# A change to a kernel

A Trainium2 kernel in raw Bass. Each change is traced through the code before it is run; then its result is given, and at the end why.

## The inputs

From the reference program:

~~~python
kernel_name = 'mk_seq_preln_d1_jaxref_r8_5138e8'
_drawn_inputs = setup_inputs
def setup_inputs(seed: int=0):
    np.random.seed(seed)
    _w = jnp.asarray
    def _L0_attn_setup():
        import jax, jax.numpy as jnp
        import numpy as np
        D_MODEL = 128
        NUM_HEADS = 16
        D_H = D_MODEL // NUM_HEADS
        BATCH, SEQ = (4, 256)
        key = jax.random.key(seed)
        kx, kq, kk, kv, ko = jax.random.split(key, 5)
        sigma = (2.0 / (D_MODEL + D_MODEL)) ** 0.5
        def trunc(k):
            return jax.random.truncated_normal(k, -3.0, 3.0, (D_MODEL, D_MODEL), dtype=jnp.float32) * sigma
        return {'x': jax.random.normal(kx, (BATCH, SEQ, D_MODEL), dtype=jnp.float32), 'Wq': trunc(kq), 'Wk': trunc(kk), 'Wv': trunc(kv), 'Wo': trunc(ko)}
    _L0_attn_in = _L0_attn_setup()
    def _L0_ffn_setup():
        import jax, jax.numpy as jnp
        import numpy as np
        BLOCK = 16
        _GRID = jnp.array([0.0, 0.5, 1.0, 1.5, 2.0, 3.0, 4.0, 6.0], dtype=jnp.float32)
        _MID = jnp.array([0.25, 0.75, 1.25, 1.75, 2.5, 3.5, 5.0], dtype=jnp.float32)
        def fp4_quant_dequant(x):
            shape = x.shape
            xb = x.reshape(shape[:-1] + (shape[-1] // BLOCK, BLOCK))
            scale = jnp.max(jnp.abs(xb), axis=-1, keepdims=True) / 6.0
            scale = jnp.maximum(scale, jnp.float32(1e-12))
            xn = xb / scale
            idx = jnp.searchsorted(_MID, jnp.abs(xn))
            q = _GRID[idx] * jnp.sign(xn) * scale
            return q.reshape(shape)
        def fp4_linear(x, w):
            xq = fp4_quant_dequant(x)
            wq = fp4_quant_dequant(w)
            return jnp.einsum('bsk,nk->bsn', xq, wq)
        key = jax.random.key(seed)
        k1, k2, k3, k4 = jax.random.split(key, 4)
        H, I = (128, 352)
        x = jax.random.normal(k1, (4, 512, H), dtype=jnp.float32)
        w_gate = jax.random.normal(k2, (I, H), dtype=jnp.float32) * 0.02
        w_up = jax.random.normal(k3, (I, H), dtype=jnp.float32) * 0.02
        w_down = jax.random.normal(k4, (H, I), dtype=jnp.float32) * 0.02
        return {'x': x, 'w_gate': w_gate, 'w_up': w_up, 'w_down': w_down}
    _L0_ffn_in = _L0_ffn_setup()
    _d = {'L0_attn_x': _L0_attn_in['x'], 'L0_attn_Wq': _L0_attn_in['Wq'], 'L0_attn_Wk': _L0_attn_in['Wk'], 'L0_attn_Wv': _L0_attn_in['Wv'], 'L0_attn_Wo': _L0_attn_in['Wo'], 'L0_ffn_w_gate': _L0_ffn_in['w_gate'], 'L0_ffn_w_up': _L0_ffn_in['w_up'], 'L0_ffn_w_down': _L0_ffn_in['w_down']}
    _x0 = _d['L0_attn_x']
    _d['L0_attn_x'] = jax.random.normal(jax.random.fold_in(jax.random.key(seed), 1), (8, 512, 128), dtype=_x0.dtype)
    del _x0
    return _d
def setup_inputs(seed=0):
    import zlib
    import numpy as np
    out = dict(_drawn_inputs(seed))
    spreads = {}
    factors = {'L0_ffn_w_gate': 5.744, 'L0_ffn_w_up': 5.587, 'L0_ffn_w_down': 5.616}
    for name, (base, spread) in spreads.items():
        noise = np.random.default_rng([zlib.crc32(name.encode()), seed]).standard_normal(out[name].shape)
        drawn = base * np.exp(spread * noise) if base else spread * noise
        out[name] = jnp.asarray(drawn.astype(out[name].dtype))
    for name, factor in factors.items():
        out[name] = (out[name] * factor).astype(out[name].dtype)
    return out
~~~

## The kernel

This version passes the check below. Parts that the changes do not touch are left out, as marked.

~~~python
from contextlib import ExitStack
import concourse.bass as bass
from concourse import mybir
ALU = mybir.AluOpType
ACT = mybir.ActivationFunctionType
AX = mybir.AxisListType.X
F32 = mybir.dt.float32
BF16 = mybir.dt.bfloat16
I32 = mybir.dt.int32
P = 128
B = 8
S = 512
D = 128
H = 16
DH = D // H
NT = S // P
G = 4
NG = H // G
SCALE = float(DH) ** -0.5
EPS = 1e-5
MASKED = -1e30
TWO_ONES = 0x3F803F80
PAIRS = ((0, 1), (0, 0), (0, 2), (1, 0), (1, 1), (2, 0))
NR = DH * len(PAIRS)
NZ = 96
NS_ROWS = NZ + 2
SU = 11
TU = 10
RING = 3
F = 352
BLK = 16
FT = 3
FR = F - (FT - 1) * P
MAGIC = 1.5 * 2.0 ** 22
NUDGE = 1.0 + 2.0 ** -22
TINY = 1e-12
def slot_order(g, first, last):
    ahead = not (last and g >= NG - 2)
    behind = not (first and g == 0)
    m = {0: ["V", "xT", "Qp", "Kp", None, "Qm"], 1: ["A3T", "A3W", None, None, "Km", None]}.get(g, [None] * 6)
    if first and g == NG - 1:
        m = ["Wg", "Wu", "Wd", None, None, None]
    order = [("OE", 0), ("T", 0), ("S", 0), (m[0], 0), ("T", 1), ("turn", 0), ("T", 2), ("S", 1), ("sh", 0), (m[4], 0),
             ("T", 3), ("S", 2), ("LN1", 0), ("T", 4), (m[1], 0), ("T", 5), ("S", 3), ("LN1", 1), ("T", 6), ("T", 7),
             ("S", 4), ("PV", 0), ("WQ", 0), ("T", 8), ("S", 5), ("LN2", 0), ("T", 9), ("LNr", 0), (m[2], 0), ("S", 6), ("S", 7),
             ("LN2", 1), ("WQ", 1), ("PV", 1), (m[5], 0), ("PV", 3), ("S", 8), ("WQ", 2), (m[3], 0), ("PV", 2),
# ... lines 47 to 57 left out
    for step, k in order:
        if step is None:
            continue
        if step in ("FS", "FR", "FN", "FQ", "FP", "FX"):
# ... lines 62 to 79 left out
SHARED = ("sh", "V", "xT", "Qp", "Kp", "A3T", "A3W", "Wg", "Wu", "Wd")
def shared_list(first, last):
    return [(g, s) for g in range(NG) for s, _ in slot_order(g, first, last) if s in SHARED]
SHARED_BEFORE = 4
SHARED_FIRST = shared_list(True, False)
SHARED_MID = shared_list(False, False)
SHARED_LAST = shared_list(False, True)
def shared_no(b, g, step):
    if isinstance(b, int) and b == 0:
        return SHARED_BEFORE + SHARED_FIRST.index((g, step)) + 1
    start = SHARED_BEFORE + len(SHARED_FIRST)
    if isinstance(b, int) and b >= B:
        done = start + (B - 2) * len(SHARED_MID) + len(SHARED_LAST)
        return done + ["A3T", "A3W"].index(step) + 1
    steps = SHARED_LAST if isinstance(b, int) and b == B - 1 else SHARED_MID
    return (b - 1) * len(SHARED_MID) + (start + steps.index((g, step)) + 1)
def part_rows(side, part):
    c = [i for i, pair in enumerate(PAIRS) if pair[side] == part]
    step = c[1] - c[0] if len(c) > 1 else 1
    assert c == list(range(c[0], c[-1] + 1, step))
    return c[0], len(c), step
def s_unit(u):
    if u < 4:
        return 3, u, 1
    if u < 8:
        return 2, u - 4, 1
    if u < 10:
        return 1, 2 * (u - 8), 2
    return 0, 0, 4
def t_place(j, a):
    if j == 0:
        return a, 0
    if j == 1:
        return 4 + a, 0
    if j == 3:
        return 4 + a, S - P
    return 8 + a // 2, (a % 2) * (S // 2)
T_UNITS = [[(0, a)] for a in range(G)] + [[(1, a), (3, a)] for a in range(G)] + \
          [[(2, a), (2, a + 1)] for a in (0, 2)]
PV_LAST = 2
MASK_NO = {0: 1, 1: 2, 3: 3, 2: 4}
def layer(nc, x, w_attn, w_gate, w_up, w_down, out, scratch):
    ctx = ExitStack()
    with ctx:
        def sb(name, shape, dt=F32):
            return ctx.enter_context(nc.sbuf_tensor(name, shape, dt))
        def pb(name, shape, dt=F32):
            return ctx.enter_context(nc.psum_tensor(name, shape, dt))
        def sem(name):
            return ctx.enter_context(nc.semaphore(name))
        xs = sb("xs", [P, (B + 1) * NT, D])
        wa = sb("wa", [P, 4, D])
        ident = sb("ident", [P, P])
        identb = sb("identb", [P, P], BF16)
        maskb = sb("maskb", [P, P], BF16)
        power = sb("power", [P, NT])
        stats = sb("stats", [P, NT, 6])
        mv = sb("mv", [P, NT, 2])
        veps = sb("veps", [P, NT])
        rstd = sb("rstd", [P, NT])
        shifted = sb("shifted", [P, NT])
        xn = sb("xn", [P, NT, D])
        xnT = sb("xnT", [P, S])
        parts = sb("parts", [P, 2, 3, S], BF16)
        rest = sb("rest", [P, 2, S])
        qk = sb("qk", [P, 2, H, S], BF16)
        nmax = sb("nmax", [P, NT, G])
        shift = sb("shift", [P, NT, 2, G], BF16)
        shrow = sb("shrow", [2 * G, S], BF16)
        vaug = sb("vaug", [P, NT, H, 32])
        pt = sb("pt", [P, 2, 10, S])
        ots = sb("ots", [P, S])
        rden = sb("rden", [P, NT, G])
        on = sb("on", [P, NT, D])
        onT = sb("onT", [P, S])
        wraw = sb("wraw", [P, 2 * FT * P + F])
        wtmp = sb("wtmp", [P, 3, 2 * FT * P + F])
        wgT = sb("wgT", [P, F])
        wuT = sb("wuT", [P, F])
        wdT = sb("wdT", [P, FT, D])
        xq = sb("xq", [P, NT * D])
        xqT = sb("xqT", [P, S])
        sg = sb("sg", [P, 2, F])
        hh = sb("hh", [P, NT * F])
        hq = sb("hq", [P, NT * F])
        hqT = sb("hqT", [P, 2, FT * P])
        amax = sb("amax", [P, NT * F // BLK])
        scl = sb("scl", [P, NT * F // BLK])
        inv = sb("inv", [P, NT * F // BLK])
        amaxx = sb("amaxx", [P, NT * D // BLK])
        sclx = sb("sclx", [P, NT * D // BLK])
        invx = sb("invx", [P, NT * D // BLK])
        ptf = pt[:, :, :, :].rearrange("p a k n -> p (a k n)")
        NH = NT * F
        hv, hc, ht = ptf[:, 0:NH], ptf[:, NH:2 * NH], ptf[:, 2 * NH:3 * NH]
        xv, xc, xt_ = (wtmp[:, i, 0:S] for i in range(3))
        ring = [pb(f"ring{i}", [P, S]) for i in range(2 * RING)]
        st, sm = ring[:RING], ring[RING:]
        ot = pb("ot", [P, S])
        sh = pb("sh", [P, S])
        shb = sh[:, :].bitcast(BF16)
        x0_loaded, xr_loaded, w_loaded, fw_loaded = sem("x0_loaded"), sem("xr_loaded"), sem("w_loaded"), sem("fw_loaded")
        first_stack = sem("first_stack")
        zeroed, tail_zeroed, stack_zeroed, consts = sem("zeroed"), sem("tail_zeroed"), sem("stack_zeroed"), sem("consts")
        ln_stats, ln_aggr, eps_added, rstd_ready = sem("ln_stats"), sem("ln_aggr"), sem("eps_added"), sem("rstd_ready")
        xn_ready = sem("xn_ready")
# ... lines 186 to 189 left out
        shift_loaded = [sem(f"shift_loaded{g}") for g in range(NG)]
        sm_full, sm_reduced = sem("sm_full"), sem("sm_reduced")
        st_full, exp_done = sem("st_full"), sem("exp_done")
        shift_hi, shift_ready = sem("shift_hi"), sem("shift_ready")
        mask_done, pv_done, ot_drained = sem("mask_done"), sem("pv_done"), sem("ot_drained")
        ot_turned, rden_ready, on_ready = sem("ot_turned"), sem("rden_ready"), sem("on_ready")
        w_quant = sem("w_quant")
        y_ready = sem("y_ready")
        passed_vector, passed_pool, passed_sync = sem("passed_vector"), sem("passed_pool"), sem("passed_sync")
        passed_pe, passed_act = sem("passed_pe"), sem("passed_act")
        block = ctx.enter_context(nc.Block())
        xv_dram = x.rearrange("b (t p) d -> p (b t) d", p=P)
        out_v = out.rearrange("b (t p) d -> p b t d", p=P)
        def rows(engine, body):
            body(0, True, False)
            with engine.Fori(1, B - 1) as b:
                body(b, False, False)
            body(B - 1, False, True)
        def wait_apart(engine, semaphore, value, passed):
            engine.wait_ge(semaphore, value)
            if not isinstance(value, int):
                engine.sem_inc(passed, 1)
        def bits(ap):
            return ap.bitcast(I32)
        def blocks(ap):
            return ap.rearrange("p (k e) -> p k e", e=BLK)
        def spread(ap, n):
            return ap[:, 0:n // BLK].unsqueeze(2).to_broadcast([P, n // BLK, BLK])
        def quantise_step(eng, i, src, n, am, sc, iv, v, c, t, dst):
            k = n // BLK
            am, sc, iv = am[:, 0:k], sc[:, 0:k], iv[:, 0:k]
            if i == 0:
                return eng.tensor_reduce(am, blocks(src), AX, ALU.max, apply_absolute_value=True)
            if i == 1:
                return eng.tensor_scalar(sc, am, 1.0 / 6.0, TINY, ALU.mult, ALU.max)
            if i == 2:
                return eng.tensor_scalar(am, sc, NUDGE, None, ALU.mult)
            if i == 3:
                return eng.reciprocal(iv, am)
            if i == 4:
                return eng.tensor_tensor(blocks(v), blocks(src), spread(iv, n), ALU.mult)
            if i == 5:
                return eng.tensor_scalar(bits(c), bits(v), 0x7F800000, None, ALU.bitwise_and)
            if i == 6:
                return eng.tensor_scalar(c, c, 1.0, MAGIC, ALU.max, ALU.mult)
            if i == 7:
                return eng.tensor_tensor(t, v, c, ALU.add)
            if i == 8:
                return eng.tensor_tensor(v, t, c, ALU.subtract)
            return eng.tensor_tensor(blocks(dst), blocks(v), spread(sc, n), ALU.mult)
        gate_bank, up_bank, h_bank = ring[0:2], ring[2:4], ring[4:6]
        f_stats, f_aggr, f_eps, f_pow = sem("f_stats"), sem("f_aggr"), sem("f_eps"), sem("f_pow")
# ... lines 242 to 247 left out
        HARGS = (hh[:, :], NH, amax, scl, inv, hv, hc, ht, hq[:, :])
        XARGS = (xn[:, :, :].rearrange("p t d -> p (t d)"), S, amaxx, sclx, invx, xv, xc, xt_, xq[:, :])
        def x_stats(dve, nb):
            for t in range(NT):
                last = nc.vector.bn_stats(stats[:, t, :], xs[:, NT * nb + t, :])
            last.then_inc(f_stats, 1)
            wait_apart(dve, f_stats, nb + 1, passed_vector)
            for t in range(NT):
                last = nc.vector.bn_aggr(mv[:, t, :], stats[:, t, :])
            last.then_inc(f_aggr, 1)
        def x_norm(act, nb):
            act.wait_ge(f_rstd, nb + 1)
            if not (isinstance(nb, int) and nb == 0):
                wait_apart(act, x_quant, nb * 7 - 2, passed_act)
            for t in range(NT):
                last = nc.scalar.activation(xn[:, t, :], xs[:, bass.ds(NT * nb + t, 1), :].rearrange("p o d -> p (o d)"), ACT.Identity,
                                            bias=shifted[:, t:t + 1], scale=rstd[:, t:t + 1])
            last.then_inc(f_norm, 1)
        def x_step(dve, nb, i):
            if i == 0:
                dve.wait_ge(f_norm, nb + 1)
            else:
                dve.wait_ge(x_quant, nb * 7 + i)
            quantise_step(nc.vector, i, *XARGS).then_inc(x_quant, 1)
        def x_scaled(dve, nb):
            dve.wait_ge(x_rounding, nb * 2 + 2)
            if not (isinstance(nb, int) and nb == 0):
                dve.wait_ge(xqT_full, nb)
            quantise_step(nc.vector, 9, *XARGS).then_inc(xq_ready, 1)
        def x_rstd(pool, n):
            wait_apart(pool, f_aggr, n + 1, passed_pool)
            nc.gpsimd.tensor_scalar(veps[:, :], mv[:, :, 1], EPS, None, ALU.add).then_inc(f_eps, 1)
            wait_apart(pool, f_eps, n + 1, passed_pool)
            nc.gpsimd.tensor_tensor(rstd[:, :], veps[:, :], power[:, :], ALU.pow).then_inc(f_pow, 1)
            wait_apart(pool, f_pow, 2 * n + 1, passed_pool)
            nc.gpsimd.tensor_tensor(shifted[:, :], mv[:, :, 0], rstd[:, :], ALU.mult).then_inc(f_pow, 1)
            wait_apart(pool, f_pow, 2 * n + 2, passed_pool)
            nc.gpsimd.tensor_scalar(shifted[:, :], shifted[:, :], -1.0, None, ALU.mult).then_inc(f_rstd, 1)
        def round_x(pool, nb):
            pool.wait_ge(x_quant, nb * 7 + 7)
            quantise_step(nc.gpsimd, 7, *XARGS).then_inc(x_rounding, 1)
            pool.wait_ge(x_rounding, nb * 2 + 1)
            quantise_step(nc.gpsimd, 8, *XARGS).then_inc(x_rounding, 1)
        ATTENTION_USES = shared_no(B, 0, "A3W")
        def turned_x(act, nb):
            act.wait_ge(xqT_full, nb + 1)
            if not (isinstance(nb, int) and nb == 0):
                act.wait_ge(gate_full, nb * NT)
            nc.scalar.activation(xqT[:, :], sh[:, :], ACT.Copy).then_inc(xqT_ready, 1)
        def turn_x(pe, nb):
            pe.wait_ge(xq_ready, nb + 1)
            pe.wait_ge(shared_drained, ATTENTION_USES - (2 if isinstance(nb, int) and nb == 0 else 0))
            if not (isinstance(nb, int) and nb == 0):
                wait_apart(pe, xqT_ready, nb, passed_pe)
            for t in range(NT):
                last = nc.tensor.transpose(sh[:, t * P:(t + 1) * P], xq[:, t * P:(t + 1) * P], ident[:, :])
            last.then_inc(xqT_full, 1)
        def gate_up(pe, b, tiles, first):
            pe.wait_ge(xqT_ready, b + 1)
            for t in tiles:
                if not (first and t < 2):
                    pe.wait_ge(h_done, b * NT + (t - 1))
                nc.tensor.matmul(gate_bank[t % 2][:, 0:F], xqT[:, t * P:(t + 1) * P], wgT[:, :], start=True, stop=True)
                nc.tensor.matmul(up_bank[t % 2][:, 0:F], xqT[:, t * P:(t + 1) * P], wuT[:, :], start=True, stop=True)\
                    .then_inc(gate_full, 1)
        FIRST_STACK = 16 * 2 * len(PAIRS)
        def parts_free(engine, nb, stored, n, passed):
            if isinstance(nb, int):
                if nb == 1:
                    engine.wait_ge(first_stack, FIRST_STACK)
            else:
                wait_apart(engine, stored, (nb - 1) * n, passed)
        def sync_attention(sp):
            def store_part(nb, side, part):
                ready, stored = ((hi_ready, hi_stored), (mid_ready, mid_stored), (lo_ready, lo_stored))[part]
                wait_apart(sp, ready, 2 * nb + 1 + side, passed_sync)
                c0, n, step = part_rows(side, part)
                sp.dma_start(scratch[nb, side, c0:c0 + (n - 1) * step + 1:step, :, :].rearrange("c p n -> p c n"),
                             parts[:, side, part, :].unsqueeze(1).to_broadcast([P, n, S])).then_inc(stored, 16)
            def load_stack(nb, g):
                wait_apart(sp, hi_stored, nb * 32, passed_sync)
                wait_apart(sp, mid_stored, nb * 32, passed_sync)
                wait_apart(sp, lo_stored, nb * 32, passed_sync)
                sp.dma_start(qk[0:NR, :, G * g:G * g + G, :].rearrange("r q h n -> r q (h n)"),
                             scratch[nb].rearrange("q c (d h) n -> (c d) q (h n)", h=H)[:, :, G * S * g:G * S * (g + 1)])\
                    .then_inc(stack_loaded[g], 16)
            def load_shift(b, g):
                wait_apart(sp, shared_drained, shared_no(b, g, "sh"), passed_sync)
                t = (g + 1) % NG
                sp.dma_start(qk[NZ:NS_ROWS, 0, G * t:G * t + G, :], shrow[:, :]).then_inc(shift_loaded[t], 16)
            sp.dma_start(xs[:, 0:NT, :], xv_dram[:, 0:NT, :]).then_inc(x0_loaded, 16)
            sp.dma_start(wa[:, :, :], w_attn).then_inc(w_loaded, 16)
# ... lines 340 to 347 left out
            for part, ready in ((0, hi_ready), (1, mid_ready), (2, lo_ready)):
                for side in range(2):
                    sp.wait_ge(ready, 1 + side)
                    for c, pair in enumerate(PAIRS):
                        if pair[side] == part:
                            sp.dma_start(qk[DH * c:DH * c + DH, side, :, :], parts[:, side, part, :])\
                                .then_inc(first_stack, 16)
            sp.wait_ge(shared_drained, SHARED_BEFORE)
            sp.dma_start(qk[NZ:NS_ROWS, 0, 0:G, :], shrow[:, :]).then_inc(shift_loaded[0], 16)
            def body(b, first, last):
                for g in range(NG):
                    if g == 0:
                        if not first:
                            wait_apart(sp, st_full, b * (NG * TU), passed_sync)
                            load_stack(b, NG - 1)
                    elif not last:
                        wait_apart(sp, st_full, b * (NG * TU) + TU * g, passed_sync)
                        load_stack(b + 1, g - 1)
                    if (g != 1 or last) and not (last and g == NG - 1):
                        load_shift(b, g)
                    if g == 0 and not last:
                        for side in range(2):
                            for part in range(3):
                                if (side, part) == (1, 1):
                                    load_shift(b, 1)
                                store_part(b + 1, side, part)
            rows(sp, body)
        def pool_attention(pool):
            nc.gpsimd.memset(ident[:, :], 0.0).then_inc(consts, 1)
            nc.gpsimd.memset(identb[:, :], 0.0).then_inc(consts, 1)
            nc.gpsimd.memset(maskb[:, :], 0.0).then_inc(consts, 1)
            nc.gpsimd.memset(power[:, :], -0.5).then_inc(consts, 1)
            pool.wait_ge(consts, 4)
            for m in (ident, identb):
                nc.gpsimd.affine_select(out=m[:, :], in_=m[:, :], compare_op=ALU.not_equal, fill=1.0, base=0,
                                        pattern=[[-1, P]], channel_multiplier=1).then_inc(consts, 1)
            nc.gpsimd.affine_select(out=maskb[:, :], in_=maskb[:, :], compare_op=ALU.is_ge, fill=MASKED, base=0,
                                    pattern=[[-1, P]], channel_multiplier=1).then_inc(consts, 1)
            def rstd_of(n):
                wait_apart(pool, ln_aggr, n + 1, passed_pool)
                nc.gpsimd.tensor_scalar(veps[:, :], mv[:, :, 1], EPS, None, ALU.add).then_inc(eps_added, 1)
                wait_apart(pool, eps_added, n + 1, passed_pool)
                nc.gpsimd.tensor_tensor(rstd[:, :], veps[:, :], power[:, :], ALU.pow).then_inc(rstd_ready, 1)
            def lowest(nb, side):
                parts_free(pool, nb, lo_stored, 32, passed_pool)
                wait_apart(pool, mid_ready, 2 * nb + 1 + side, passed_pool)
                nc.gpsimd.tensor_tensor(parts[:, side, 2, :], rest[:, side, :], parts[:, side, 1, :],
                                        ALU.subtract).then_inc(lo_ready, 1)
            nc.gpsimd.memset(xs[:, B * NT:, :], 0.0).then_inc(tail_zeroed, 1)
            nc.gpsimd.memset(vaug[:, :, :, :], 0.0).then_inc(zeroed, 1)
            pool.wait_ge(zeroed, 1)
            nc.gpsimd.memset(vaug[:, :, :, DH:DH + 1], 1.0).then_inc(zeroed, 1)
            rstd_of(0)
            nc.gpsimd.memset(qk[:, 1, :, :].bitcast(I32), 0).then_inc(stack_zeroed, 1)
            nc.gpsimd.memset(wraw[:, 0:2 * FT * P].rearrange("p (w t k) -> p w t k", w=2, t=FT)[:, :, FT - 1, :], 0.0).then_inc(zeroed, 1)
            lowest(0, 0)
            lowest(0, 1)
            rstd_of(1)
            def keep_causal(g, j, b):
                if j == 2:
                    v = pt[:, g % 2, 8:10, :].rearrange("p k (e n) -> p (k e) n", e=2)[:, :, 0:P]
                else:
                    bank, col = t_place(j, 0)
                    v = pt[:, g % 2, bank:bank + G, col:col + P]
                nc.gpsimd.affine_select(out=v, in_=v, compare_op=ALU.is_ge, fill=0.0, base=0,
                                        pattern=[[0, G], [1, P]], channel_multiplier=-1).then_inc(mask_done, 1)
            def body(b, first, last):
                for g in range(NG):
                    for step, k in slot_order(g, first, last):
                        if step == "T" and k in (3, 7, 9):
                            wait_apart(pool, exp_done, b * (NG * TU) + (TU * g + k + 1), passed_pool)
                            for j in {3: (0,), 7: (1, 3), 9: (2,)}[k]:
                                keep_causal(g, j, b)
# ... lines 421 to 426 left out
                        elif step == "FR":
                            x_rstd(pool, k)
                        elif step == "FP":
                            round_x(pool, k)
            rows(pool, body)
        def scalar_attention(act):
            def hi(nb, side, no):
                act.wait_ge(shared_full, no)
                parts_free(act, nb, hi_stored, 32, passed_act)
                nc.scalar.activation(parts[:, side, 0, :], sh[:, :], ACT.Copy).then_inc(hi_ready, 1)
            def mid(nb, side):
                act.wait_ge(rest_ready, 2 * nb + 1 + side)
                parts_free(act, nb, mid_stored, 32, passed_act)
                nc.scalar.activation(parts[:, side, 1, :], rest[:, side, :], ACT.Copy).then_inc(mid_ready, 1)
            def drain(dst, src, no):
                act.wait_ge(shared_full, no)
                nc.scalar.activation(dst, src, ACT.Copy).then_inc(shared_drained, 1)
# ... lines 444 to 449 left out
            def body(b, first, last):
                for g in range(NG):
                    for step, k in slot_order(g, first, last):
                        if step == "T":
                            if k == 0 and not (first and g < 2):
                                act.wait_ge(pv_done, b * NG + (g - 1))
                            act.wait_ge(st_full, b * (NG * TU) + (TU * g + k + 1))
                            nc.scalar.activation(pt[:, g % 2, k, :], st[(TU * g + k) % RING][:, :], ACT.Exp, scale=SCALE).then_inc(exp_done, 1)
                        elif step == "OE":
                            act.wait_ge(pv_done, b * NG + g)
# ... lines 460 to 463 left out
                        elif step == "V":
                            if not first:
                                act.wait_ge(pv_done, b * NG)
                            else:
                                act.wait_ge(zeroed, 3)
                            drain(vaug[:, :, :, 0:DH], sh[:, :].rearrange("p (t h d) -> p t h d", t=NT, h=H),
# ... lines 470 to 498 left out
        def vector_attention(dve):
            def ln_a(nb, half):
                for t in (2 * half, 2 * half + 1):
                    last = nc.vector.bn_stats(stats[:, t, :], xs[:, NT * nb + t, :])
                if half == 0:
                    return
                last.then_inc(ln_stats, 1)
                wait_apart(dve, ln_stats, nb + 1, passed_vector)
                for t in range(NT):
                    last = nc.vector.bn_aggr(mv[:, t, :], stats[:, t, :])
                last.then_inc(ln_aggr, 1)
            def ln_b(nb, half):
                dve.wait_ge(rstd_ready, nb + 1)
                for t in (2 * half, 2 * half + 1):
                    last = nc.vector.tensor_scalar(xn[:, t, :], xs[:, NT * nb + t, :], mv[:, t, 0:1], rstd[:, t:t + 1],
                                                   ALU.subtract, ALU.mult)
                if half == 1:
                    last.then_inc(xn_ready, 1)
            def remainder(nb, side):
                dve.wait_ge(hi_ready, 2 * nb + 1 + side)
                if not (isinstance(nb, int) and nb == 0):
                    dve.wait_ge(lo_ready, 2 * nb)
                nc.vector.tensor_tensor(rest[:, side, :], sh[:, :], parts[:, side, 0, :], ALU.subtract).then_inc(rest_ready, 1)
                dve.wait_ge(rest_ready, 2 * nb + 1 + side)
                dve.sem_inc(shared_drained, 1)
            def reduce_unit(slot, u, bank):
                i, a, k = s_unit(u)
                n0 = slot * SU
                if u == 0 and not (isinstance(slot, int) and slot == 0):
                    dve.wait_ge(shift_ready, slot)
                dve.wait_ge(sm_full, n0 + (u + 1))
                w = P * (i + 1)
                nc.vector.tensor_reduce(nmax[:, i, a:a + k], sm[bank][:, 0:k * w].rearrange("p (k n) -> p k n", k=k),
                                        AX, ALU.max, negate=True).then_inc(sm_reduced, 1)
            def split_shift(slot):
                dve.wait_ge(sm_reduced, slot * SU + SU)
                nmv = nmax[:, :, :]
                nc.vector.tensor_copy(shift[:, :, 0, :], nmv).then_inc(shift_hi, 1)
                dve.wait_ge(shift_hi, slot + 1)
                nc.vector.tensor_tensor(shift[:, :, 1, :], nmv, shift[:, :, 0, :], ALU.subtract).then_inc(shift_ready, 1)
            def normalise(g, slot):
                ov = ot[:, :].rearrange("p (t a e) -> p t a e", t=NT, a=G)
                dve.wait_ge(ot_turned, slot + 1)
                nc.vector.reciprocal(rden[:, :, :], ov[:, :, :, DH]).then_inc(rden_ready, 1)
                dve.wait_ge(rden_ready, slot + 1)
                nc.vector.tensor_tensor(on[:, :, G * DH * g:G * DH * (g + 1)].rearrange("p t (a d) -> p t a d", a=G),
                                        ov[:, :, :, 0:DH], rden[:, :, :].unsqueeze(3).to_broadcast([P, NT, G, DH]),
                                        ALU.mult).then_inc(on_ready, 1)
            def add_x(b, no):
                dve.wait_ge(shared_full, no)
                xb = xs[:, bass.ds(NT * b, NT), :]
                nc.vector.tensor_tensor(xb, xb, sh[:, :].rearrange("p (t d) -> p t d", t=NT), ALU.add).then_inc(shared_drained, 1)
            def quantise_weights(i):
                NW = 2 * FT * P + F
                if i == 0:
                    dve.wait_ge(fw_loaded, 16 * (2 * FT + 1))
                else:
                    dve.wait_ge(w_quant, i)
                quantise_step(nc.vector, i, wraw[:, :], NW, amax, scl, inv, wtmp[:, 0, :], wtmp[:, 1, :], wtmp[:, 2, :],
                              wraw[:, :]).then_inc(w_quant, 1)
            dve.wait_ge(x0_loaded, 16)
            ln_a(0, 0)
            ln_a(0, 1)
            ln_b(0, 0)
            ln_b(0, 1)
            nc.vector.memset(qk[:, 0, :, :].bitcast(I32), 0).then_inc(stack_zeroed, 1)
            remainder(0, 0)
            remainder(0, 1)
            dve.wait_ge(stack_zeroed, 2)
            nc.vector.memset(qk[NZ:NS_ROWS, 1, :, :].bitcast(I32), TWO_ONES).then_inc(stack_zeroed, 1)
            dve.wait_ge(xr_loaded, 16)
            ln_a(1, 0)
            ln_a(1, 1)
            ln_b(1, 0)
            ln_b(1, 1)
            for s0 in range(2):
                for u in range(SU):
                    reduce_unit(s0, u, (s0 * SU + u) % RING)
                if s0 == 1:
                    dve.wait_ge(shared_full, SHARED_BEFORE)
                split_shift(s0)
            def body(b, first, last):
                for g in range(NG):
                    for step, k in slot_order(g, first, last):
                        if step == "S":
                            reduce_unit(b * NG + (g + 2), k, (SU * g + k) % RING)
                        elif step == "split":
                            dve.wait_ge(shared_full, shared_no(b, g, "sh"))
                            split_shift(b * NG + (g + 2))
                        elif step == "LN1":
                            if first and k == 0:
                                dve.wait_ge(tail_zeroed, 1)
                            ln_a(b + 2, k)
                        elif step == "LN2":
                            ln_b(b + 2, k)
                        elif step == "Qp":
                            remainder(b + 1, 0)
                        elif step == "Kp":
                            remainder(b + 1, 1)
                        elif step == "turn":
# ... lines 599 to 619 left out
        def tensor_attention(pe):
            def claim(no):
                if not (isinstance(no, int) and no == 1):
                    pe.wait_ge(shared_drained, no - 1)
            def transpose_x(nb, no):
                pe.wait_ge(xn_ready, nb + 1)
                claim(no)
                for t in range(NT):
                    last = nc.tensor.transpose(sh[:, t * P:(t + 1) * P], xn[:, t, :], ident[:, :])
                last.then_inc(shared_full, 1)
            def project(side, no):
                claim(no)
                nc.tensor.matmul(sh[:, :], wa[:, side, :], xnT[:, :], start=True, stop=True).then_inc(shared_full, 1)
            def project_v(no):
                claim(no)
                for t in range(NT):
                    last = nc.tensor.matmul(sh[:, t * P:(t + 1) * P], xnT[:, t * P:(t + 1) * P], wa[:, 2, :],
                                            start=True, stop=True)
                last.then_inc(shared_full, 1)
            def max_unit(g, u, bank):
                i, a0, k = s_unit(u)
                w = P * (i + 1)
                for a in range(a0, a0 + k):
                    h = G * g + a
                    o = sm[bank][:, (a - a0) * w:(a - a0 + 1) * w]
                    nc.tensor.matmul(o, qk[0:NZ, 0, h, P * i:P * i + P], qk[0:NZ, 1, h, 0:w], start=True, stop=False)
                    last = nc.tensor.matmul(o[:, w - P:w], identb[:, :], maskb[:, :], start=False, stop=True)
                last.then_inc(sm_full, 1)
            def exp_unit(g, u, b, first):
                n = TU * g + u
                if n >= RING:
                    pe.wait_ge(exp_done, b * (NG * TU) + (n - RING + 1))
                elif n == 0 and not first:
                    pe.wait_ge(exp_done, b * (NG * TU))
                for j, a in T_UNITS[u]:
                    bank, col = t_place(j, a)
                    w = S - P * j
                    h = G * g + a
                    o = st[n % RING][:, col:col + w]
                    last = nc.tensor.matmul(o, qk[0:NS_ROWS, 1, h, P * j:P * j + P], qk[0:NS_ROWS, 0, h, P * j:S],
                                            start=True, stop=True)
                last.then_inc(st_full, 1)
            def weigh_v(g, j, b):
                pe.wait_ge(mask_done, b * (NG * NT) + (NT * g + MASK_NO[j]))
                for a in range(G):
                    bank, col = t_place(j, a)
                    w = S - P * j
                    last = nc.tensor.matmul(ot[32 * a:32 * a + 32, P * j:S], vaug[:, j, G * g + a, :],
                                            pt[:, g % 2, bank, col:col + w], start=(j == 0), stop=(j == PV_LAST),
                                            skip_group_check=True)
                if j == PV_LAST:
                    last.then_inc(pv_done, 1)
            def transpose_o(slot):
                pe.wait_ge(ot_drained, slot + 1)
                for t in range(NT):
                    last = nc.tensor.transpose(ot[:, t * P:(t + 1) * P], ots[:, t * P:(t + 1) * P], ident[:, :])
                last.then_inc(ot_turned, 1)
            def transpose_on(nb, no):
                pe.wait_ge(on_ready, nb * NG + NG)
                claim(no)
                for t in range(NT):
                    last = nc.tensor.transpose(sh[:, t * P:(t + 1) * P], on[:, t, :], ident[:, :])
                last.then_inc(shared_full, 1)
            def project_o(no):
                claim(no)
                for t in range(NT):
                    last = nc.tensor.matmul(sh[:, t * P:(t + 1) * P], onT[:, t * P:(t + 1) * P], wa[:, 3, :],
                                            start=True, stop=True)
                last.then_inc(shared_full, 1)
            def turn_weights(step, no):
                pe.wait_ge(w_quant, 10)
                claim(no)
                at = {"Wg": 0, "Wu": FT * P, "Wd": 2 * FT * P}[step]
                for t in range(FT):
                    n = min(P, F - t * P)
                    if step == "Wd":
                        last = nc.tensor.transpose(sh[0:n, t * P:t * P + P], wraw[:, at + t * P:at + t * P + n], ident[:, :])
                    else:
                        last = nc.tensor.transpose(sh[:, t * P:t * P + n], wraw[0:n, at + t * P:at + t * P + P],
                                                   ident[0:n, 0:n])
                last.then_inc(shared_full, 1)
            def transpose_shift(slot, no):
                pe.wait_ge(shift_ready, slot + 1)
                claim(no)
                for t in range(NT):
                    last = nc.tensor.transpose(shb[0:2 * G, t * P:(t + 1) * P],
                                               shift[:, t, :, :].rearrange("p r a -> p (r a)"), identb[:, :])
                last.then_inc(shared_full, 1)
            pe.wait_ge(consts, 7)
            pe.wait_ge(w_loaded, 16)
            transpose_x(0, 1)
            project(0, 2)
            project(1, 3)
            for s0 in range(2):
                pe.wait_ge(first_stack, FIRST_STACK)
                for u in range(SU):
                    n = s0 * SU + u
                    if n >= RING:
                        pe.wait_ge(sm_reduced, n - RING + 1)
                    max_unit(s0, u, n % RING)
                if s0 == 0:
                    transpose_shift(0, 4)
            def body(b, first, last):
                for g in range(NG):
                    for step, k in slot_order(g, first, last):
                        if step == "T":
                            if k == 0:
                                pe.wait_ge(shift_loaded[g], b * 16 + 16)
                            exp_unit(g, k, b, first)
                        elif step == "sh":
                            transpose_shift(b * NG + (g + 1), shared_no(b, g, "sh"))
                        elif step == "S":
                            ga = (g + 2) % NG
                            if k == 0 and not (first and g < 2):
                                pe.wait_ge(stack_loaded[ga], b * 16 + (0 if g < 2 else 16))
                            n = SU * g + k
                            if n < RING:
                                n = {0: RING - 1 if first else RING - 2, 1: RING - 1}.get(n)
                            if n is not None:
                                pe.wait_ge(sm_reduced, b * (NG * SU) + (2 * SU + n - RING + 1))
                            max_unit(ga, k, (SU * g + k) % RING)
                        elif step == "PV":
# ... lines 742 to 763 left out
            pe.wait_ge(exp_done, B * NG * TU)
            pe.wait_ge(sm_reduced, B * NG * SU)
            transpose_o(B * NG - 1)
            turn_x(pe, 0)
            pe.wait_ge(xqT_ready, 1)
            transpose_on(B - 1, shared_no(B, 0, "A3T"))
            gate_up(pe, 0, (0, 1), True)
            project_o(shared_no(B, 0, "A3W"))
            gate_up(pe, 0, (2, 3), True)
        def ffn_rows(engine, body):
            body(0, True, (True, True))
            with engine.Fori(1, B - 2) as b:
                body(b, False, (True, True))
            body(B - 2, False, (True, False))
            body(B - 1, False, (False, False))
        def vector_ffn(dve):
            def h_step(b, i):
                if i:
                    dve.wait_ge(h_quant, b * 7 + i)
                quantise_step(nc.vector, i, *HARGS).then_inc(h_quant, 1)
            def h_scaled(b):
                dve.wait_ge(h_rounding, b * 2 + 2)
                if not (isinstance(b, int) and b == 0):
                    dve.wait_ge(hqT_full, b * NT)
                quantise_step(nc.vector, 9, *HARGS).then_inc(hq_ready, 1)
            def multiply(b, t):
                dve.wait_ge(silu_done, b * NT + (t + 1))
                nc.vector.tensor_tensor(hh[:, F * t:F * t + F], sg[:, t % 2, :], up_bank[t % 2][:, 0:F],
                                        ALU.mult).then_inc(h_done, 1)
            def body(b, first, x_rows):
                def x(*steps):
                    if x_rows[1]:
                        for i in steps:
                            x_step(dve, b + 2, i)
# ... lines 798 to 816 left out
            h_scaled(B - 1)
        def pool_ffn(pool):
            def round_h(b):
                pool.wait_ge(h_quant, b * 7 + 7)
                quantise_step(nc.gpsimd, 7, *HARGS).then_inc(h_rounding, 1)
                pool.wait_ge(h_rounding, b * 2 + 1)
                quantise_step(nc.gpsimd, 8, *HARGS).then_inc(h_rounding, 1)
            def body(b, first, x_rows):
                if x_rows[1]:
                    round_x(pool, b + 2)
                    x_rstd(pool, b + 3)
                round_h(b)
# ... lines 829 to 832 left out
            def turned_h(b, tiles):
                for t in tiles:
                    act.wait_ge(hqT_full, b * NT + (t + 1))
                    nc.scalar.activation(hqT[:, t % 2, 0:(FT - 1) * P], h_bank[t % 2][:, 0:(FT - 1) * P], ACT.Copy)
                    nc.scalar.activation(hqT[0:FR, t % 2, (FT - 1) * P:], h_bank[t % 2][0:FR, (FT - 1) * P:FT * P], ACT.Copy)\
                        .then_inc(hqT_ready, 1)
            def silu(b, tiles, first):
                for t in tiles:
                    act.wait_ge(gate_full, b * NT + (t + 1))
                    if not (first and t < 2):
                        act.wait_ge(h_done, b * NT + (t - 1))
                    nc.scalar.activation(sg[:, t % 2, :], gate_bank[t % 2][:, 0:F], ACT.Silu).then_inc(silu_done, 1)
            def finish(b):
                act.wait_ge(down_full, b + 1)
                nc.scalar.activation(xs[:, bass.ds(NT * b, NT), :], ot[:, :].rearrange("p (t d) -> p t d", t=NT),
                                     ACT.Copy).then_inc(y_done, 1)
# ... lines 849 to 873 left out
                def turn_h(t):
                    if not (first and t < 2):
                        pe.wait_ge(hqT_ready, b * NT + (t - 1))
                    for f in range(FT):
                        n = min(P, F - f * P)
                        last = nc.tensor.transpose(h_bank[t % 2][0:n, f * P:(f + 1) * P], hq[:, F * t + f * P:F * t + f * P + n],
                                                   ident[:, :])
                    last.then_inc(hqT_full, 1)
                def down(t):
                    pe.wait_ge(hqT_ready, b * NT + (t + 1))
                    for f in range(FT):
                        n = min(P, F - f * P)
                        last = nc.tensor.matmul(ot[:, t * P:(t + 1) * P], hqT[0:n, t % 2, f * P:(f + 1) * P], wdT[0:n, f, :],
                                                start=False, stop=(t == NT - 1 and f == FT - 1), skip_group_check=True)
                    if t == NT - 1:
                        last.then_inc(down_full, 1)
# ... lines 890 to 894 left out
            def body(b, first, x_rows):
                if not first:
                    gate_up(pe, b, (2, 3), False)
                if x_rows[0]:
                    turn_x(pe, b + 1)
                    gate_up(pe, b + 1, (0, 1), False)
                if not first:
                    down_row(b - 1, isinstance(b, int) and b == 1)
# ... lines 903 to 908 left out
        def sync_ffn(sp):
            def store(b):
                wait_apart(sp, y_done, b + 1, passed_sync)
                sp.dma_start(out_v[:, b, :, :], xs[:, bass.ds(NT * b, NT), :]).then_inc(stored, 16)
            store(0)
            with sp.Fori(1, B) as b:
                store(b)
            sp.wait_ge(stored, 16 * B)
        @block.sync
        def _(sp):
            sync_attention(sp)
            sync_ffn(sp)
        @block.gpsimd
        def _(pool):
            pool_attention(pool)
            pool_ffn(pool)
        @block.scalar
        def _(act):
            scalar_attention(act)
            scalar_ffn(act)
        @block.vector
        def _(dve):
            vector_attention(dve)
            vector_ffn(dve)
        @block.tensor
        def _(pe):
            tensor_attention(pe)
            tensor_ffn(pe)
def kernel(**inputs):
# ... lines 938 to 941 left out
    def turned(name, by_width):
        w = _np.asarray(inputs[name]).T
        return w.reshape(D, H, DH).transpose(0, 2, 1).reshape(D, D) if by_width else w
# ... lines 945 to 950 left out
    aps = {k: nc.dram_tensor(k, a.shape, _mybir.dt.from_np(a.dtype), kind="ExternalInput").ap() for k, a in arrays.items()}
    out = nc.dram_tensor("out", (B, S, D), _mybir.dt.float32, kind="ExternalOutput").ap()
    scratch = nc.dram_tensor("stack_rows", (B, 2, len(PAIRS), D, S), _mybir.dt.bfloat16, kind="Internal").ap()
# ... lines 954 to 957 left out
~~~

## The check

Each version is built for the chip and then run in the instruction-level simulator with its race detector on. The run must end, and the outputs must be finite and agree with the reference within bounds. A version can fail by a data race, a semaphore race, a deadlock, NaN or inf, wrong values, a read of memory that it has not written, or a refusal by the build. The simulator fills memory that was never written with NaN and refuses most reads of bytes that still belong to an earlier tile. The race detector takes semaphore waits and drains, with what follows from them, as order. Queue order serves between TensorE's matmuls and transposes, except in the row-tile case below; on another engine it does not order a compute instruction's write after an earlier compute instruction's read, whatever the distance. It also counts as data races, when nothing orders them, two engines on one PSUM bank and 32-partition quadrant, reads included; two matmuls from different row tiles of one tiling mode into one bank and quadrant; and two Pool instructions in which different Q7 cores both read or both write the same 16 partitions, the cores being counted from each operand's start partition. A wait on an engine's compute instruction covers its earlier compute instructions. Most reads of SBUF or PSUM bytes last written under another tensor's name are refused, padding included.

## Change 1, to the kernel above

~~~diff
--- before.py
+++ after.py
@@ -19,6 +19,7 @@
 SCALE = float(DH) ** -0.5
 EPS = 1e-5
 MASKED = -1e30
+LEAST = -3e38
 TWO_ONES = 0x3F803F80
 PAIRS = ((0, 1), (0, 0), (0, 2), (1, 0), (1, 1), (2, 0))
 NR = DH * len(PAIRS)
@@ -132,6 +133,7 @@
         ident = sb("ident", [P, P])
         identb = sb("identb", [P, P], BF16)
         maskb = sb("maskb", [P, P], BF16)
+        maskrow = sb("maskrow", [P, S])
         power = sb("power", [P, NT])
         stats = sb("stats", [P, NT, 6])
         mv = sb("mv", [P, NT, 2])
@@ -143,7 +145,7 @@
         parts = sb("parts", [P, 2, 3, S], BF16)
         rest = sb("rest", [P, 2, S])
         qk = sb("qk", [P, 2, H, S], BF16)
-        nmax = sb("nmax", [P, NT, G])
+        rowmax = sb("rowmax", [P, NT, G])
         shift = sb("shift", [P, NT, 2, G], BF16)
         shrow = sb("shrow", [2 * G, S], BF16)
         vaug = sb("vaug", [P, NT, H, 32])
@@ -377,12 +379,14 @@
             nc.gpsimd.memset(identb[:, :], 0.0).then_inc(consts, 1)
             nc.gpsimd.memset(maskb[:, :], 0.0).then_inc(consts, 1)
             nc.gpsimd.memset(power[:, :], -0.5).then_inc(consts, 1)
-            pool.wait_ge(consts, 4)
+            nc.gpsimd.memset(maskrow[:, :], 0.0).then_inc(consts, 1)
+            pool.wait_ge(consts, 5)
             for m in (ident, identb):
                 nc.gpsimd.affine_select(out=m[:, :], in_=m[:, :], compare_op=ALU.not_equal, fill=1.0, base=0,
                                         pattern=[[-1, P]], channel_multiplier=1).then_inc(consts, 1)
-            nc.gpsimd.affine_select(out=maskb[:, :], in_=maskb[:, :], compare_op=ALU.is_ge, fill=MASKED, base=0,
-                                    pattern=[[-1, P]], channel_multiplier=1).then_inc(consts, 1)
+            for m in (maskb[:, :], maskrow[:, S - P:S]):
+                nc.gpsimd.affine_select(out=m, in_=m, compare_op=ALU.is_ge, fill=MASKED, base=0,
+                                        pattern=[[-1, P]], channel_multiplier=1).then_inc(consts, 1)
             def rstd_of(n):
                 wait_apart(pool, ln_aggr, n + 1, passed_pool)
                 nc.gpsimd.tensor_scalar(veps[:, :], mv[:, :, 1], EPS, None, ALU.add).then_inc(eps_added, 1)
@@ -526,16 +530,21 @@
                 n0 = slot * SU
                 if u == 0 and not (isinstance(slot, int) and slot == 0):
                     dve.wait_ge(shift_ready, slot)
-                dve.wait_ge(sm_full, n0 + (u + 1))
                 w = P * (i + 1)
-                nc.vector.tensor_reduce(nmax[:, i, a:a + k], sm[bank][:, 0:k * w].rearrange("p (k n) -> p k n", k=k),
-                                        AX, ALU.max, negate=True).then_inc(sm_reduced, 1)
+                if k == 1:
+                    wait_apart(dve, sm_full, n0 + (u + 1), passed_vector)
+                    nc.vector.tensor_tensor_reduce(sm[bank][:, 0:w], sm[bank][:, 0:w], maskrow[:, S - w:S], 1.0, LEAST,
+                                                   ALU.add, ALU.max, rowmax[:, i, a:a + 1]).then_inc(sm_reduced, 1)
+                else:
+                    dve.wait_ge(sm_full, n0 + (u + 1))
+                    nc.vector.tensor_reduce(rowmax[:, i, a:a + k], sm[bank][:, 0:k * w].rearrange("p (k n) -> p k n", k=k),
+                                            AX, ALU.max).then_inc(sm_reduced, 1)
             def split_shift(slot):
                 dve.wait_ge(sm_reduced, slot * SU + SU)
-                nmv = nmax[:, :, :]
-                nc.vector.tensor_copy(shift[:, :, 0, :], nmv).then_inc(shift_hi, 1)
+                nc.vector.tensor_scalar(shift[:, :, 0, :], rowmax[:, :, :], -1.0, None, ALU.mult).then_inc(shift_hi, 1)
                 dve.wait_ge(shift_hi, slot + 1)
-                nc.vector.tensor_tensor(shift[:, :, 1, :], nmv, shift[:, :, 0, :], ALU.subtract).then_inc(shift_ready, 1)
+                nc.vector.scalar_tensor_tensor(shift[:, :, 1, :], rowmax[:, :, :], -1.0, shift[:, :, 0, :],
+                                               ALU.mult, ALU.subtract).then_inc(shift_ready, 1)
             def normalise(g, slot):
                 ov = ot[:, :].rearrange("p (t a e) -> p t a e", t=NT, a=G)
                 dve.wait_ge(ot_turned, slot + 1)
@@ -571,6 +580,7 @@
             ln_a(1, 1)
             ln_b(1, 0)
             ln_b(1, 1)
+            dve.wait_ge(consts, 9)
             for s0 in range(2):
                 for u in range(SU):
                     reduce_unit(s0, u, (s0 * SU + u) % RING)
@@ -642,8 +652,9 @@
                 for a in range(a0, a0 + k):
                     h = G * g + a
                     o = sm[bank][:, (a - a0) * w:(a - a0 + 1) * w]
-                    nc.tensor.matmul(o, qk[0:NZ, 0, h, P * i:P * i + P], qk[0:NZ, 1, h, 0:w], start=True, stop=False)
-                    last = nc.tensor.matmul(o[:, w - P:w], identb[:, :], maskb[:, :], start=False, stop=True)
+                    last = nc.tensor.matmul(o, qk[0:NZ, 0, h, P * i:P * i + P], qk[0:NZ, 1, h, 0:w], start=True, stop=(k == 1))
+                    if k > 1:
+                        last = nc.tensor.matmul(o[:, w - P:w], identb[:, :], maskb[:, :], start=False, stop=True)
                 last.then_inc(sm_full, 1)
             def exp_unit(g, u, b, first):
                 n = TU * g + u
@@ -705,7 +716,7 @@
                     last = nc.tensor.transpose(shb[0:2 * G, t * P:(t + 1) * P],
                                                shift[:, t, :, :].rearrange("p r a -> p (r a)"), identb[:, :])
                 last.then_inc(shared_full, 1)
-            pe.wait_ge(consts, 7)
+            pe.wait_ge(consts, 9)
             pe.wait_ge(w_loaded, 16)
             transpose_x(0, 1)
             project(0, 2)
~~~

### Trace

1. The hunks, in order.
 - `LEAST = -3e38` is a new constant.
 - `maskrow` is a new SBUF tensor [128, 512] fp32, 2048 bytes per partition.
 - `nmax` becomes `rowmax`, with the same shape [128, 4, 4].
 - Pool gains one memset, waits for `consts` 5, and runs its last `affine_select` over `maskb` and `maskrow[:, S - P:S]`.
 - `reduce_unit` splits. With k == 1 it runs `tensor_tensor_reduce` in place on `sm[bank]`, with the accumulator into `rowmax`. Otherwise it runs `tensor_reduce` without negation.
 - `split_shift` negates with `tensor_scalar` and `scalar_tensor_tensor`.
 - The vector queue gains `dve.wait_ge(consts, 9)`.
 - `max_unit` drops the mask matmul for k == 1.
 - The tensor queue waits for `consts` 9 instead of 7.

2. Space. The printed `sb` tensors come to about 170,272 bytes per partition: `pt` 40960, `qk` 32768, `xs` 18432, `wtmp` 13440 and the rest. Adding 2048 gives about 172,320. The Trainium skill's SBUF page gives about 208 KiB usable, so some 40 KB remain. PSUM is unchanged at six ring banks plus `ot` and `sh`, eight in all.

3. Count of `consts`. There are five memsets: `ident`, `identb`, `maskb`, `power`, `maskrow`. `pool.wait_ge(consts, 5)` covers all of them, so the selects follow completed writes. Two selects for the identities and two for the masks bring the total to 9. Both outside waits are for 9, the full total, so no subset of increments can meet them early. Pool's wait at 5 cannot be met by a select, since the selects come after it on the same queue. No printed line waits for the old 7. Any wait in the left-out lines cannot be judged.

4. Can the new vector wait deadlock? Pool's constant work opens `pool_attention` and depends on nothing outside Pool. It finishes before `rstd_of(0)`. The vector wait stands after `ln_b(1, 1)` and no Pool constant depends on it. It closes.

5. Mask contents. `maskrow` is zero in columns 0..383. Columns 384..511 get the pattern `[[-1, P]]` with `channel_multiplier=1`, so p - n >= 0 keeps 0 and otherwise -1e30 is written. That is the same predicate as `maskb`. The units with k == 1 are u 0..3 (i = 3, w = 512) and u 4..7 (i = 2, w = 384). `maskrow[:, S - w:S]` is columns 0..511 or 128..511, and in both the last 128 hold the triangle. The removed matmul added the mask to `o[:, w - P:w]`, which are the same columns. Units 8, 9 (k = 2) and 10 (k = 4) keep the matmul through `if k > 1`.

6. Is the new operand mix legal? `tensor_tensor_reduce` reads `sm[bank]` from PSUM and `maskrow` from SBUF. The PSUM page allows a VectorE instruction only one PSUM tensor input, and there is one. The output is fp32 in PSUM, a 4-byte dtype, and starts on the bank. Input and output have exactly the same pattern, so no element is overwritten before it is read. The accumulator goes to `rowmax[:, i, a:a + 1]`, [128, 1] fp32. The operation is add with scale 1.0, then max from -3e38, which fits fp32. The smallest candidates are near -1e30, and every row keeps at least its diagonal. The instruction's exact argument order is not printed. The arguments have the shape of output, two inputs, scale, initial value, two operations and accumulator, and nothing printed contradicts that.

7. Does the in-place write collide with TensorE on the bank? The write is part of an instruction that increments `sm_reduced`. In the prologue, `pe.wait_ge(sm_reduced, n - RING + 1)` for n = 3 waits for 1, unit 0's reduction, on the same bank 0.
 For the body with b = 0, g = 0, k = 0, the last prologue unit is 21, on bank 0. n becomes 2 and the wait is 22 + 2 - 2 = 22, so unit 21 is done. k = 1 also waits for 22. k = 2 has no wait of its own, but bank 2's unit 20 is covered by the earlier 22.
 In a middle trip, the previous row ends with local units 42 and 43 on banks 0 and 1. k = 0 waits for b*44 + 21, covering unit 42, and k = 1 for b*44 + 22, covering unit 43. Bank 2's unit 41 is older.
 At the end `pe.wait_ge(sm_reduced, B * NG * SU)` waits for 352 before the banks are reused by the printed `turn_x` and `gate_up`. Each wait is on the vector instruction's completion, so reads and writes are both over.

8. Vector against its own earlier access to the bank. Unit n + 3 waits for `sm_full` n + 4. TensorE increments that only after waiting for the reduction of unit n. The chain orders the new write after the earlier read and write.

9. The vector's wait. `wait_apart(dve, sm_full, n0 + (u + 1), passed_vector)` waits, then increments `passed_vector` only when the value is a loop expression. Printed code increments `passed_vector` but shows no wait on it, so extra increments meet nothing. For k == 1 TensorE now increments `sm_full` on the single remaining matmul, still once per unit: eleven per slot, 22 after the prologue.

10. Accumulation group. With k == 1, `start=True, stop=True` covers columns 0:w in one matmul. The bits are cleared and the data overwritten, so every column the vector reads is fresh. For k > 1 each head has its start, then its mask matmul, before the next head, as before. Nothing is left open in a bank when another start arrives.

11. `rowmax` hazards. u = 0 of slot 1 or later waits `shift_ready` slot, which `scalar_tensor_tensor` of the preceding slot increments as the last reader. A wait on it also covers the earlier `tensor_scalar`. `split_shift` waits `sm_reduced` slot*11 + 11, so the accumulator values have landed even though a same-engine read needs a semaphore. All 16 columns are written: i = 3 and i = 2 by single units, i = 1 by two pairs, i = 0 by one group of four.

12. Signs. Formerly `nmax` = -max, high = bf16(-max), low = -max - high. Now high = bf16(rowmax * -1). Low is (rowmax * -1) - high, from `ALU.mult, ALU.subtract` with in1 the high part. Identical. The wait `shift_hi` slot + 1 still separates the high write from its read. `shift` is overwritten only after the printed `shared_full` waits, which stay. No printed line still names `nmax`.

13. Pool neighbours. The two mask selects touch different tensors and each reads only its own memset's output, which the wait at 5 covers. `maskrow` is never written again and the vector reads it only after 9. The removed negation and matmul took no wait with them.

14. Weighing. The riskiest new access is the vector's write into `sm[bank]` beside TensorE's next matmul there. It is closed by `pe.wait_ge(sm_reduced, ...)` in prologue and body. The mask columns, the signs and the `consts` counts agree. What remains is the builder's treatment of `tensor_tensor_reduce` and the unseen lines. The forecast is that the version passes.

Verdict before the run: it passes the check (chance of passing: 80 in 100).

### Result

The version passed the check.

## Why change 1 passed

A near version read memory that it had not written, or went out of bounds:

~~~text
RuntimeError: Attempt to read data for sbuf tensor maskrow (id: 11) accessed memory that's uninitialized
~~~

From that version to this one (the hunks that bear on the fault; 5 others are left out):

~~~diff
--- before.py
+++ after.py
@@ -380,10 +380,12 @@
             nc.gpsimd.memset(maskb[:, :], 0.0).then_inc(consts, 1)
             nc.gpsimd.memset(power[:, :], -0.5).then_inc(consts, 1)
-            pool.wait_ge(consts, 4)
+            nc.gpsimd.memset(maskrow[:, :], 0.0).then_inc(consts, 1)
+            pool.wait_ge(consts, 5)
             for m in (ident, identb):
                 nc.gpsimd.affine_select(out=m[:, :], in_=m[:, :], compare_op=ALU.not_equal, fill=1.0, base=0,
                                         pattern=[[-1, P]], channel_multiplier=1).then_inc(consts, 1)
-            nc.gpsimd.affine_select(out=maskb[:, :], in_=maskb[:, :], compare_op=ALU.is_ge, fill=MASKED, base=0,
-                                    pattern=[[-1, P]], channel_multiplier=1).then_inc(consts, 1)
+            for m in (maskb[:, :], maskrow[:, S - P:S]):
+                nc.gpsimd.affine_select(out=m, in_=m, compare_op=ALU.is_ge, fill=MASKED, base=0,
+                                        pattern=[[-1, P]], channel_multiplier=1).then_inc(consts, 1)
             def rstd_of(n):
                 wait_apart(pool, ln_aggr, n + 1, passed_pool)
@@ -529,18 +531,19 @@
                 if u == 0 and not (isinstance(slot, int) and slot == 0):
                     dve.wait_ge(shift_ready, slot)
-                dve.wait_ge(sm_full, n0 + (u + 1))
                 w = P * (i + 1)
                 if k == 1:
-                    nc.vector.tensor_tensor_reduce(out=junk[:, 0:w], in0=sm[bank][:, 0:w], in1=maskrow[:, S - w:S], scale=1.0, scalar=-3e38,
-                        op0=ALU.add, op1=ALU.max, accum_out=nmax[:, i, a:a+1]).then_inc(sm_reduced, 1)
+                    wait_apart(dve, sm_full, n0 + (u + 1), passed_vector)
+                    nc.vector.tensor_tensor_reduce(sm[bank][:, 0:w], sm[bank][:, 0:w], maskrow[:, S - w:S], 1.0, LEAST,
+                                                   ALU.add, ALU.max, rowmax[:, i, a:a + 1]).then_inc(sm_reduced, 1)
                 else:
-                    nc.vector.tensor_reduce(nmax[:, i, a:a + k], sm[bank][:, 0:k * w].rearrange("p (k n) -> p k n", k=k),
-                                        AX, ALU.max, negate=True).then_inc(sm_reduced, 1)
+                    dve.wait_ge(sm_full, n0 + (u + 1))
+                    nc.vector.tensor_reduce(rowmax[:, i, a:a + k], sm[bank][:, 0:k * w].rearrange("p (k n) -> p k n", k=k),
+                                            AX, ALU.max).then_inc(sm_reduced, 1)
             def split_shift(slot):
                 dve.wait_ge(sm_reduced, slot * SU + SU)
-                nmv = nmax[:, :, :]
-                nc.vector.tensor_copy(shift[:, :, 0, :], nmv).then_inc(shift_hi, 1)
+                nc.vector.tensor_scalar(shift[:, :, 0, :], rowmax[:, :, :], -1.0, None, ALU.mult).then_inc(shift_hi, 1)
                 dve.wait_ge(shift_hi, slot + 1)
-                nc.vector.tensor_tensor(shift[:, :, 1, :], nmv, shift[:, :, 0, :], ALU.subtract).then_inc(shift_ready, 1)
+                nc.vector.scalar_tensor_tensor(shift[:, :, 1, :], rowmax[:, :, :], -1.0, shift[:, :, 0, :],
+                                               ALU.mult, ALU.subtract).then_inc(shift_ready, 1)
             def normalise(g, slot):
                 ov = ot[:, :].rearrange("p (t a e) -> p t a e", t=NT, a=G)
@@ -578,4 +581,5 @@
             ln_b(1, 0)
             ln_b(1, 1)
+            dve.wait_ge(consts, 9)
             for s0 in range(2):
                 for u in range(SU):
~~~

The place most easily broken is the new read of `maskrow[:, S - w:S]` in `reduce_unit`. The near version already declared `maskrow` and read it as `in1`, but no instruction in it wrote the tensor. Its run stopped with "Attempt to read data for sbuf tensor maskrow (id: 11) accessed memory that's uninitialized".

This version writes all 512 columns with `nc.gpsimd.memset(maskrow[:, :], 0.0)`. It then puts the triangle into the last 128 through `for m in (maskb[:, :], maskrow[:, S - P:S])`, after `pool.wait_ge(consts, 5)`. The reader is ordered behind both by `dve.wait_ge(consts, 9)`: five memsets and four selects make 9, so only the full total meets it.

The deciding rule is the check's: a Vector instruction's read of SBUF that was never written fails. That Pool and Vector need a semaphore between them comes from the Trainium skill's architecture page.

The in-place write to `sm[bank]` is the other risk. `pe.wait_ge(sm_reduced, n - RING + 1)` and its body form keep TensorE off a bank until its reduction has completed, and the PSUM page's limit of one PSUM tensor input is met.

The trace in hindsight. Steps 3, 5 and 13 decided it: nine increments, all 512 columns written, and the reader behind `consts` 9.

Step 7 is false where it says the banks are "reused by the printed `turn_x` and `gate_up`": `turn_x` writes `sh`, and of the two only `gate_up` uses the ring. Of the `sm` banks it writes just `ring[3]`; `turn_h` writes the other two through `h_bank`, later on the same queue. Its waits recount correctly: 22 for the first trip, b*44 + 21 and b*44 + 22 in the middle, 352 at the end. The 170,272 bytes of step 2 also recount.

Step 6 left the argument order of `tensor_tensor_reduce` as a guess. The near version's keywords `out`, `in0`, `in1`, `scale`, `scalar`, `op0`, `op1`, `accum_out` stand in that same order, and the pass settles it for the builder and simulator. A chip was not run.

To carry over. When a change moves a mask from a matmul into a new SBUF operand of a Vector instruction, find the instructions that write every column it reads, and recount the semaphore total that the reader waits for.
